# A change to a kernel

A Trainium2 kernel in Tile for eight cores. Each change is traced through the code before it is run; then its result is given, and at the end why.

## The inputs

From the reference program:

~~~python
kernel_name = 'mk_xattn_ffn_d1_seqx_r4_77a25b'
~~~

The reference program's inputs, by name, type and shape, before any split over the cores:

~~~text
x: bfloat16 [4, 1024, 256]
ctx_1024: bfloat16 [4, 154, 256]
L0_xattn_ln_m_g: bfloat16 [256]
L0_xattn_ln_m_b: bfloat16 [256]
L0_xattn_ln_l_g: bfloat16 [256]
L0_xattn_ln_l_b: bfloat16 [256]
L0_xattn_Wq: bfloat16 [256, 1024]
L0_xattn_Wkv: bfloat16 [256, 2048]
L0_xattn_Wout: bfloat16 [1024, 256]
L0_ffn_Wg: bfloat16 [256, 8]
L0_ffn_bg: bfloat16 [8]
L0_ffn_W1: bfloat16 [8, 256, 1024]
L0_ffn_b1: bfloat16 [8, 1024]
L0_ffn_W2: bfloat16 [8, 1024, 256]
L0_ffn_b2: bfloat16 [8, 256]
~~~

## The kernel

This version passes the check below.

~~~python
from contextlib import ExitStack
from concourse import mybir, bass
from concourse.replica_groups import get_cc_xor_peer_info
F32 = mybir.dt.float32
BF = mybir.dt.bfloat16
I32 = mybir.dt.int32
AF = mybir.ActivationFunctionType
ALU = mybir.AluOpType
AX = mybir.AxisListType
R_MAX, R_MIN = 1e25, 1e-30
def input_shard_spec():
    return {
        "x": (("core_a", "core_b"), None, None),
        "ctx_1024": (("core_a", "core_b"), None, None),
    }
def exact(tc, ins, xown, gbf, idn, wg, bgr, pri, w1, w2, b1f, fin):
    nc = tc.nc
    x, ctx = ins["x"], ins["ctx_1024"]
    EPS = 1e-5
    KS = [128] * 9 + [26]
    with (
        tc.sbuf_pool(name="ec", bufs=1) as cp,
        tc.sbuf_pool(name="ew", bufs=1) as wp,
        tc.psum_pool(name="es", bufs=1) as ps,
        tc.psum_pool(name="eg", bufs=2) as pg,
    ):
        src = cp.tile([128, 10, 256], BF, name="src")
        nc.vector.memset(src[:, 9, :], 0.0)
        nc.sync.dma_start(out=src[:, 0:8, :], in_=x[0].rearrange("(t p) d -> p t d", p=128))
        nc.sync.dma_start(out=src[:, 8, :], in_=ctx[0, 0:128, :])
        nc.sync.dma_start(out=src[0:26, 9, :], in_=ctx[0, 128:154, :])
        wq = cp.tile([128, 2, 1024], BF, name="wq")
        nc.sync.dma_start(out=wq[:], in_=ins["L0_xattn_Wq"].rearrange("(k p) n -> p k n", p=128))
        wkv = cp.tile([128, 2, 2048], BF, name="wkv")
        nc.sync.dma_start(out=wkv[:], in_=ins["L0_xattn_Wkv"].rearrange("(k p) n -> p k n", p=128))
        wo = cp.tile([128, 8, 256], BF, name="wo")
        nc.sync.dma_start(out=wo[:], in_=ins["L0_xattn_Wout"].rearrange("(j p) n -> p j n", p=128))
        b2 = cp.tile([8, 256], BF, name="b2")
        nc.sync.dma_start(out=b2[:], in_=ins["L0_ffn_b2"][:, :])
        def norms(n, get, dst, a, b, nm):
            mv = cp.tile([128, n, 2], F32, name=nm + "v")
            r = cp.tile([128, n], F32, name=nm + "r")
            for t in range(n):
                st = wp.tile([128, 6], F32, name="st")
                nc.vector.bn_stats(out=st[:], in_=get(t))
                nc.vector.bn_aggr(out=mv[:, t, :], in_=st[:])
            nc.gpsimd.tensor_scalar(out=r[:], in0=mv[:, :, 1], scalar1=a, scalar2=b, op0=ALU.mult, op1=ALU.add)
            nc.scalar.activation(r[:], r[:], AF.Sqrt)
            nc.vector.reciprocal(r[:], r[:])
            for t in range(n):
                nc.gpsimd.tensor_scalar(out=dst[:, t, :], in0=get(t), scalar1=mv[:, t, 0:1], scalar2=r[:, t:t + 1], op0=ALU.subtract, op1=ALU.mult)
        latT = cp.tile([128, 2, 1280], BF, name="latT")
        ownT = cp.tile([128, 2, 512], BF, name="ownT")
        xh = cp.tile([128, 12, 256], BF, name="xh")
        ch = cp.tile([128, 2, 256], BF, name="ch")
        norms(12, lambda t: src[:, t, :] if t < 8 else xown[:, t - 8, :], xh, 1.0 + EPS, EPS * EPS, "nx")
        norms(2, lambda t: src[:, 8 + t, :], ch, 1.0, EPS, "nc")
        for t in range(14):
            hat = xh[:, t, :] if t < 12 else ch[:, t - 12, :]
            dst, c0 = (ownT, (t - 8) * 128) if 8 <= t < 12 else (latT, (t if t < 8 else t - 4) * 128)
            g = pg.tile([128, 2, 128], BF, name="g")
            gi = 0 if t < 12 else 2
            for k in range(2):
                nc.tensor.transpose(g[:, k, :], hat[:, k * 128:(k + 1) * 128], idn[:])
                nc.scalar.activation(dst[:, k, c0:c0 + 128], g[:, k, :], AF.Identity, bias=gbf[:, gi + 1, k:k + 1], scale=gbf[:, gi, k:k + 1])
        OT = cp.tile([128, 8, 512], BF, name="OT")
        for j in range(8):
            KT = wp.tile([128, 1178], BF, name="KT")
            QT = wp.tile([128, 512], BF, name="QT")
            V = wp.tile([128, 10, 128], BF, name="V")
            for c0, n in ((0, 512), (512, 512), (1024, 154)):
                g = pg.tile([128, 512], F32, name="g")
                for k in range(2):
                    nc.tensor.matmul(g[:, 0:n], wkv[:, k, j * 128:(j + 1) * 128], latT[:, k, c0:c0 + n], start=(k == 0), stop=(k == 1))
                nc.scalar.copy(KT[:, c0:c0 + n], g[:, 0:n])
            g = pg.tile([128, 512], F32, name="g")
            for k in range(2):
                nc.tensor.matmul(g[:], wq[:, k, j * 128:(j + 1) * 128], ownT[:, k, :], start=(k == 0), stop=(k == 1))
            nc.scalar.copy(QT[:], g[:])
            for t0, n in ((0, 4), (4, 4), (8, 2)):
                g = pg.tile([128, 4, 128], F32, name="g")
                for t in range(n):
                    for k in range(2):
                        nc.tensor.matmul(g[:, t, :], latT[:, k, (t0 + t) * 128:(t0 + t + 1) * 128], wkv[:, k, 1024 + j * 128:1024 + (j + 1) * 128], start=(k == 0), stop=(k == 1))
                nc.scalar.copy(V[:, t0:t0 + n, :], g[:, 0:n, :])
            Or = wp.tile([128, 4, 2, 64], F32, name="Or")
            sm = wp.tile([128, 4, 2, 1], F32, name="sm")
            for i in range(2):
                hs = slice(64 * i, 64 * i + 64)
                for q in range(4):
                    S = ps.tile([128, 1178], F32, name="S")
                    for c0, n in ((0, 512), (512, 512), (1024, 154)):
                        nc.tensor.matmul(S[:, c0:c0 + n], QT[hs, q * 128:(q + 1) * 128], KT[hs, c0:c0 + n], start=True, stop=True)
                    Sb = wp.tile([128, 1178], F32, name="Sb", bufs=1)
                    nc.scalar.copy(Sb[:], S[:])
                    m = wp.tile([128, 1], F32, name="m")
                    nc.vector.reduce_max(m[:], Sb[:], axis=AX.X)
                    nc.gpsimd.tensor_scalar(out=m[:], in0=m[:], scalar1=-0.125, scalar2=None, op0=ALU.mult)
                    P = wp.tile([128, 1178], BF, name="P")
                    nc.scalar.activation(P[:], Sb[:], AF.Exp, bias=m[:], scale=0.125, accum_out=sm[:, q, i, :])
                    T = ps.tile([128, 10, 128], BF, name="T")
                    PT = wp.tile([128, 10, 128], BF, name="PT")
                    for t in range(10):
                        nc.tensor.transpose(T[0:KS[t], t, :], P[:, t * 128:t * 128 + KS[t]], idn[:])
                    nc.scalar.copy(PT[:, 0:9, :], T[:, 0:9, :])
                    nc.scalar.copy(PT[0:26, 9, :], T[0:26, 9, :])
                    O = ps.tile([128, 64], F32, name="O")
                    for t in range(10):
                        nc.tensor.matmul(O[:], PT[0:KS[t], t, :], V[0:KS[t], t, hs], start=(t == 0), stop=(t == 9))
                    nc.scalar.copy(Or[:, q, i, :], O[:])
            On = wp.tile([128, 4, 2, 64], BF, name="On")
            nc.vector.reciprocal(sm[:], sm[:])
            nc.gpsimd.tensor_tensor(On[:], Or[:], sm[:].to_broadcast([128, 4, 2, 64]), op=ALU.mult)
            g = pg.tile([128, 512], BF, name="g")
            for q in range(4):
                nc.tensor.transpose(g[:, q * 128:(q + 1) * 128], On[:, q].rearrange("p a b -> p (a b)"), idn[:])
            nc.scalar.copy(OT[:, j, :], g[:])
        x1 = cp.tile([128, 4, 256], F32, name="x1")
        def add(q, g, scale):
            y = wp.tile([128, 256], F32, name="y")
            nc.scalar.activation(y[:], g[:], AF.Copy, scale=scale)
            nc.gpsimd.tensor_tensor(x1[:, q, :], y[:], x1[:, q, :], op=ALU.add)
        nc.gpsimd.tensor_copy(x1[:], xown[:])
        for q in range(4):
            g = pg.tile([128, 256], F32, name="g")
            for j in range(8):
                nc.tensor.matmul(g[:], OT[:, j, q * 128:(q + 1) * 128], wo[:, j, :], start=(j == 0), stop=(j == 7))
            add(q, g, 1.0)
        xn = cp.tile([128, 4, 256], BF, name="xn")
        norms(4, lambda t: x1[:, t, :], xn, 1.0, EPS, "nz")
        xnT = cp.tile([128, 2, 512], BF, name="xnT")
        for k in range(2):
            g = pg.tile([128, 512], BF, name="g")
            for t in range(4):
                nc.tensor.transpose(g[:, t * 128:(t + 1) * 128], xn[:, t, k * 128:(k + 1) * 128], idn[:])
            nc.scalar.copy(xnT[:, k, :], g[:])
        ones = cp.tile([1, 128], BF, name="ones")
        nc.vector.memset(ones[:], 1.0)
        g = pg.tile([128, 4, 8], F32, name="g")
        for t in range(4):
            nc.tensor.matmul(g[:, t, :], ones[:], bgr[:], start=True, stop=False)
            for k in range(2):
                nc.tensor.matmul(g[:, t, :], xnT[:, k, t * 128:(t + 1) * 128], wg[:, k, :], start=False, stop=(k == 1))
        mx = cp.tile([128, 4, 1], F32, name="mx")
        lg = cp.tile([128, 4, 8], F32, name="lg")
        oh = cp.tile([128, 4, 8], F32, name="oh")
        ex = cp.tile([128, 4, 8], F32, name="ex")
        wt = cp.tile([128, 4, 1], F32, name="wt")
        nc.vector.reduce_max(mx[:], g[:], axis=AX.X)
        nc.vector.tensor_tensor(lg[:], g[:], mx[:].to_broadcast([128, 4, 8]), op=ALU.subtract)
        nc.scalar.activation(ex[:], lg[:], AF.Exp)
        nc.vector.reduce_sum(wt[:], ex[:], axis=AX.X)
        nc.vector.reciprocal(wt[:], wt[:])
        nc.vector.scalar_tensor_tensor(out=oh[:], in0=lg[:], scalar=0.0, in1=pri[:], op0=ALU.is_ge, op1=ALU.mult)
        nc.vector.reduce_max(mx[:], oh[:], axis=AX.X)
        nc.vector.tensor_tensor(oh[:], pri[:], mx[:].to_broadcast([128, 4, 8]), op=ALU.is_equal)
        ohb = cp.tile([128, 4, 8], BF, name="ohb")
        nc.vector.tensor_copy(ohb[:], oh[:])
        nc.vector.tensor_tensor(oh[:], oh[:], wt[:].to_broadcast([128, 4, 8]), op=ALU.mult)
        g = pg.tile([8, 512], BF, name="g")
        for t in range(4):
            nc.tensor.transpose(g[0:8, t * 128:(t + 1) * 128], ohb[:, t, :], idn[:])
        ohT = cp.tile([8, 512], BF, name="ohT")
        nc.vector.tensor_copy(ohT[:], g[:])
        for q in range(4):
            g = pg.tile([128, 256], F32, name="g")
            nc.tensor.matmul(g[:], ohT[:, q * 128:(q + 1) * 128], b2[:], start=True, stop=True)
            add(q, g, wt[:, q, :])
        for e in range(8):
            hT = wp.tile([128, 8, 512], BF, name="hT")
            for c in range(8):
                g = pg.tile([128, 512], F32, name="g")
                for k in range(2):
                    nc.tensor.matmul(g[:], w1[:, e, k, c * 128:(c + 1) * 128], xnT[:, k, :], start=(k == 0), stop=(k == 1))
                nc.scalar.activation(hT[:, c, :], g[:], AF.Silu, bias=b1f[:, e, c:c + 1])
            for q in range(4):
                g = pg.tile([128, 256], F32, name="g")
                for c in range(8):
                    nc.tensor.matmul(g[:], hT[:, c, q * 128:(q + 1) * 128], w2[:, e, c, :], start=(c == 0), stop=(c == 7))
                add(q, g, oh[:, q, e:e + 1])
        nc.gpsimd.tensor_copy(fin[:], x1[:])
def kernel(tc, ins, outs):
    nc = tc.nc
    out = outs[0][:, :, :].flatten_outer_dims()
    x, ctx = ins["x"], ins["ctx_1024"]
    with (
        tc.sbuf_pool(name="const", bufs=1) as cp,
        tc.sbuf_pool(name="work", bufs=2) as wp,
        ExitStack() as att,
    ):
        ppool = att.enter_context(tc.sbuf_pool(name="pp", bufs=4))
        ap = att.enter_context(tc.sbuf_pool(name="ap", bufs=1))
        ps = att.enter_context(tc.psum_pool(name="ps", bufs=2))
        po = att.enter_context(tc.psum_pool(name="po", bufs=1))
        pg = att.enter_context(tc.psum_pool(name="pg", bufs=2))
        def load(eng, shape, src, nm, pool=None):
            t = (pool or cp).tile(shape, BF, name=nm)
            eng.dma_start(out=t[:], in_=src)
            return t
        xs = ap.tile([128, 8, 256], BF, name="xs")
        for g in range(2):
            nc.sync.dma_start(out=xs[:, g * 4:g * 4 + 4, :], in_=x[0, g * 512:(g + 1) * 512, :].rearrange("(t p) d -> p t d", p=128))
        one = cp.tile([128, 1], F32, name="one")
        nc.vector.memset(one[:], 1.0)
        dmy = cp.tile([128, 1], F32, name="dmy")
        gb = cp.tile([128, 4, 2], BF, name="gb")
        cs = ap.tile([128, 2, 256], BF, name="cs")
        nc.scalar.dma_start(out=cs[:, 0, :], in_=ctx[0, 0:128, :])
        nc.scalar.dma_start(out=cs[0:26, 1, :], in_=ctx[0, 128:154, :])
        nc.scalar.preload_act_table_set("natural_log_exp_and_others")
        nc.scalar.activation(dmy[:], one[:], AF.Exp)
        for i, nm in enumerate(("ln_l_g", "ln_l_b", "ln_m_g", "ln_m_b")):
            eng = nc.sync if i < 2 else nc.scalar
            eng.dma_start(out=gb[:, i, :], in_=ins["L0_xattn_" + nm].rearrange("(k p) -> p k", p=128))
        pid = nc.sync.partition_id()
        own0 = nc.sync.snap((pid % 2) * 512)
        wkv = ins["L0_xattn_Wkv"].rearrange("(k p) n -> p k n", p=128)
        wk = load(nc.sync, [128, 2, 512], wkv[:, :, bass.ds(own0, 512)], "wk", ap)
        wq = load(nc.sync, [128, 2, 512], ins["L0_xattn_Wq"].rearrange("(k p) n -> p k n", p=128)[:, :, bass.ds(own0, 512)], "wq", ap)
        wv = load(nc.sync, [128, 2, 512], wkv[:, :, bass.ds(nc.sync.snap(own0 + 1024), 512)], "wv", ap)
        xown = load(nc.sync, [128, 4, 256], x[0, bass.ds(own0, 512), :].rearrange("(t p) d -> p t d", p=128), "xown")
        wo = load(nc.sync, [128, 4, 256], ins["L0_xattn_Wout"][bass.ds(own0, 512), :].rearrange("(j p) n -> p j n", p=128), "wo")
        wg = load(nc.sync, [128, 2, 8], ins["L0_ffn_Wg"].rearrange("(k p) n -> p k n", p=128), "wg")
        bgr = load(nc.sync, [1, 8], ins["L0_ffn_bg"][None, :], "bgr")
        b2 = load(nc.sync, [128, 8, 2], ins["L0_ffn_b2"].rearrange("e (c p) -> p e c", p=128), "b2")
        b1 = load(nc.sync, [128, 8, 8], ins["L0_ffn_b1"].rearrange("e (c p) -> p e c", p=128), "b1")
        b1z = cp.tile([128, 1024], BF, name="b1z")
        nc.gpsimd.memset(b1z[:], 0.0)
        nc.sync.dma_start(out=b1z[0:8, :], in_=ins["L0_ffn_b1"][:, :])
        b1f = cp.tile([128, 8, 8], F32, name="b1f")
        b2f = cp.tile([128, 8, 2], F32, name="b2f")
        w1 = cp.tile([128, 8, 2, 1024], BF, name="w1")
        w2 = cp.tile([128, 8, 8, 256], BF, name="w2")
        for e in range(8):
            nc.sync.dma_start(out=w1[:, e, :, :], in_=ins["L0_ffn_W1"][e].rearrange("(k p) n -> p k n", p=128))
            nc.sync.dma_start(out=w2[:, e, :, :], in_=ins["L0_ffn_W2"][e].rearrange("(k p) n -> p k n", p=128))
        EPS = 1e-5
        wz = cp.tile([128, 512], BF, name="wz")
        nc.vector.memset(wz[:], 0.0)
        def warm(pool, name, n, rhs=None, lhsT=None):
            z = pool.tile([128, 512], F32, name=name)
            lhsT = wz[:, 0:128] if lhsT is None else lhsT
            for _ in range(n):
                nc.tensor.matmul(z[0:lhsT.shape[1], :], lhsT, wz[:] if rhs is None else rhs, start=True, stop=True)
        warm(pg, "g", 12)
        idn = cp.tile([128, 128], BF, name="idn")
        nc.gpsimd.memset(idn[:], 0.0)
        nc.gpsimd.affine_select(out=idn[:], in_=idn[:], pattern=[[-1, 128]], compare_op=ALU.not_equal, fill=1.0, base=0, channel_multiplier=1)
        allf = cp.tile([128, 4, 8, 256], BF, name="allf")
        latT = ap.tile([128, 2, 1184], BF, name="latT")
        nc.gpsimd.memset(latT[:, :, 1178:1184], 0.0)
        V = ap.tile([128, 9, 8, 65], BF, name="V")
        Vt = ap.tile([128, 2, 2, 65], BF, name="Vt")
        mv = cp.tile([128, 10, 2], F32, name="mv")
        nc.vector.memset(mv[:, 8:10, :], 1.0)
        sd = cp.tile([128, 10], F32, name="sd")
        rs = cp.tile([128, 10], F32, name="rs")
        nmx = cp.tile([128, 10], F32, name="nmx")
        xh = ap.tile([128, 10, 256], BF, name="xh")
        gbf = cp.tile([128, 4, 2], F32, name="gbf")
        XA, XB = 1.0 + EPS, EPS * EPS
        eps = cp.tile([128, 2], F32, name="eps")
        nc.vector.memset(eps[:, 0:1], EPS)
        nc.vector.memset(eps[:, 1:2], XB)
        def lnT(t0, n, col, gi, parts):
            for t in range(t0, t0 + n):
                p = parts[t - t0]
                src = xs[:, t, :] if t < 8 else cs[0:p, t - 8, :]
                if t in (1, 5):
                    nc.scalar.activation(xh[0:p, t, :], src, AF.Identity, bias=nmx[0:p, t:t + 1], scale=rs[0:p, t:t + 1])
                    continue
                nc.vector.tensor_scalar(out=xh[0:p, t, :], in0=src, scalar1=mv[0:p, t, 0:1], scalar2=rs[0:p, t:t + 1], op0=ALU.subtract, op1=ALU.mult)
            w = sum(parts)
            tp = pg.tile([128, 2, 512], BF, name="g")
            for k in range(2):
                c = 0
                for t in range(t0, t0 + n):
                    p = parts[t - t0]
                    nc.tensor.transpose(tp[:, k, c:c + p], xh[0:p, t, k * 128:(k + 1) * 128], idn[0:p, 0:p])
                    c += p
            if t0 < 8:
                nc.scalar.activation(latT[:, 0, col:col + w], tp[:, 0, 0:w], AF.Identity, bias=gbf[:, gi + 1, 0:1], scale=gbf[:, gi, 0:1])
            for k in range(t0 < 8, 2):
                nc.vector.tensor_scalar(out=latT[:, k, col:col + w], in0=tp[:, k, 0:w], scalar1=gbf[:, gi, k:k + 1], scalar2=gbf[:, gi + 1, k:k + 1], op0=ALU.mult, op1=ALU.add)
        plan = {}
        def at(b, j, t, fn, *a):
            plan.setdefault((b, j, t), []).append(lambda: fn(*a))
        QT = [ap.tile([128, 2, 512], BF, name=f"QT{j}") for j in range(4)]
        KT = [ap.tile([128, 1184], BF, name=f"KT{j}") for j in range(4)]
        KP = []
        def kproj(j, c0, n, ev=None):
            g = pg.tile([128, 512], F32, name="g")
            for k in range(2):
                nc.tensor.matmul(g[:, 0:n], wk[:, k, j * 128:(j + 1) * 128], latT[:, k, c0:c0 + n], start=(k == 0), stop=(k == 1))
            if ev == 3:
                KP.append(g)
            elif ev is None:
                nc.vector.tensor_copy(KT[j][:, c0:c0 + n], g[:, 0:n])
            else:
                nc.scalar.copy(KT[j][:, c0:c0 + n], g[:, 0:n])
        def qproj(j, b):
            g = pg.tile([128, 512], F32, name="g")
            for k in range(2):
                nc.tensor.matmul(g[:], wq[:, k, j * 128:(j + 1) * 128], latT[:, k, bass.ds(own_pe if b else oth_pe, 512)], start=(k == 0), stop=(k == 1))
            nc.vector.tensor_copy(QT[j][:, b, :], g[:])
        def vproj(j, t0, n):
            g = pg.tile([128, 2, 128], F32, name="g")
            for t in range(n):
                for k in range(2):
                    nc.tensor.matmul(g[:, t, :], latT[:, k, (t0 + t) * 128:(t0 + t) * 128 + 128], wv[:, k, j * 128:(j + 1) * 128], start=(k == 0), stop=(k == 1))
            nc.vector.tensor_copy(V[:, t0:t0 + n, 2 * j:2 * j + 2, 0:64], g[:, 0:n, :].rearrange("p t (a b) -> p t a b", a=2))
        def vtail(h):
            g = pg.tile([128, 128], F32, name="g")
            for c in range(4):
                j = 2 * h + c // 2
                for k in range(2):
                    nc.tensor.matmul(g[32 * c:32 * c + 32, :], latT[:, k, 1152:1184], wv[:, k, j * 128:(j + 1) * 128], start=(k == 0), stop=(k == 1), skip_group_check=True, tile_position=(0, 32 * c))
            nc.vector.tensor_copy(Vt[:, h, :, 0:64], g[:].rearrange("p (a b) -> p a b", a=2))
        def hat(t):
            if t in (1, 5):
                nc.scalar.activation(xh[:, t, :], xs[:, t, :], AF.Identity, bias=nmx[:, t:t + 1], scale=rs[:, t:t + 1])
            else:
                nc.vector.tensor_scalar(out=xh[:, t, :], in0=xs[:, t, :], scalar1=mv[:, t, 0:1], scalar2=rs[:, t:t + 1], op0=ALU.subtract, op1=ALU.mult)
        def xT(g):
            tp = [ps.tile([128, 512], BF, name="S") for _ in range(2)]
            for t in (0, 2, 1, 3):
                for k in range(2):
                    nc.tensor.transpose(tp[k][:, t * 128:(t + 1) * 128], xh[:, g * 4 + t, k * 128:(k + 1) * 128], idn[:])
            return tp
        def evT(g, tp, k):
            dst = latT[:, k, g * 512:(g + 1) * 512]
            if k:
                nc.vector.tensor_scalar(out=dst, in0=tp[1][:], scalar1=gbf[:, 0, 1:2], scalar2=gbf[:, 1, 1:2], op0=ALU.mult, op1=ALU.add)
            else:
                nc.scalar.activation(dst, tp[0][:], AF.Identity, bias=gbf[:, 1, 0:1], scale=gbf[:, 0, 0:1])
        def rstd(c0, n):
            x = c0 < 8
            nc.scalar.activation(sd[:, c0:c0 + n], mv[:, c0:c0 + n, 1], AF.Ln, scale=XA if x else 1.0, bias=eps[:, 1:2] if x else eps[:, 0:1])
            nc.scalar.activation(rs[:, c0:c0 + n], sd[:, c0:c0 + n], AF.Exp, scale=-0.5)
        def rmean(c0, n):
            nc.vector.scalar_tensor_tensor(out=nmx[:, c0:c0 + n], in0=mv[:, c0:c0 + n, 0], scalar=-1.0, in1=rs[:, c0:c0 + n], op0=ALU.mult, op1=ALU.mult)
        def vfirst(t):
            z = pg.tile([128, 8, 64], F32, name="g")
            for k in range(2):
                nc.tensor.matmul(z[:], latT[:, k, t * 128:(t + 1) * 128], wv[:, k, :], start=(k == 0), stop=(k == 1))
            if t:
                nc.vector.tensor_copy(V[:, t, :, 0:64], z[:])
            else:
                nc.scalar.copy(V[:, t, :, 0:64], z[:])
        order = ExitStack()
        order.enter_context(tc.manual_schedule(engines={mybir.EngineType.PE, mybir.EngineType.DVE, mybir.EngineType.Activation}))
        ST = {}
        def bs(t):
            ST[t] = wp.tile([128, 6], F32, name="st", bufs=4)
            p = 26 if t == 9 else 128
            nc.vector.bn_stats(out=ST[t][0:p, :], in_=xs[:, t, :] if t < 8 else cs[0:p, t - 8, :])
        def ba(t):
            p = 26 if t == 9 else 128
            nc.vector.bn_aggr(out=mv[0:p, t, :], in_=ST[t][0:p, :])
        bs(0)
        for t in range(1, 5):
            bs(t)
            ba(t - 1)
        rstd(0, 4)
        nc.vector.tensor_copy(gbf[:], gb[:])
        bs(5)
        ba(4)
        rmean(0, 4)
        for t in (0, 1, 2, 3):
            hat(t)
        tp0 = xT(0)
        own_pe = nc.tensor.snap(nc.tensor.partition_id() % 2 * 512)
        oth_pe = nc.tensor.snap(512 - own_pe)
        oth_q = [oth_pe, nc.tensor.snap(oth_pe + 256)]
        evT(0, tp0, 0)
        bs(6)
        ba(5)
        evT(0, tp0, 1)
        bs(7)
        ba(6)
        ba(7)
        kproj(0, 0, 512, 3)
        rstd(4, 4)
        rmean(4, 4)
        for t in (5, 4, 6, 7):
            hat(t)
        vfirst(0)
        tp1 = xT(1)
        warm(pg, "g", 3)
        bs(8)
        bs(9)
        evT(1, tp1, 0)
        evT(1, tp1, 1)
        nc.scalar.copy(KT[0][:, 0:512], KP[0][:])
        qh = [po.tile([128, 256], F32, name=f"O{i}") for i in range(2)]
        for i in range(2):
            for k in range(2):
                nc.tensor.matmul(qh[i][:], wq[:, k, 0:128], latT[:, k, bass.ds(oth_q[i], 256)], start=(k == 0), stop=(k == 1))
        ba(8)
        ba(9)
        nc.vector.tensor_copy(QT[0][:, 0, 0:256], qh[0][:])
        nc.scalar.copy(QT[0][:, 0, 256:512], qh[1][:])
        rstd(8, 2)
        at(0, 0, 1, vfirst, 3)
        at(0, 0, 1, lnT, 8, 2, 1024, 2, [128, 26])
        nc.gpsimd.memset(V[:, :, :, 64:65], 1.0)
        nc.gpsimd.memset(Vt[:, :, :, 64:65], 1.0)
        nc.gpsimd.tensor_copy(b1f[:], b1[:])
        nc.gpsimd.tensor_copy(b2f[:], b2[:])
        pri = cp.tile([128, 4, 8], F32, name="pri")
        for e in range(8):
            nc.gpsimd.memset(pri[:, :, e:e + 1], float(8 - e))
        onb = cp.tile([128, 128], BF, name="onb")
        nc.gpsimd.memset(onb[:], 1.0)
        tri = cp.tile([128, 128], BF, name="tri")
        nc.gpsimd.memset(tri[:], 1.0)
        nc.gpsimd.affine_select(out=tri[:], in_=tri[:], pattern=[[1, 128]], compare_op=ALU.is_gt, fill=0.0, base=0, channel_multiplier=-1)
        iof = cp.tile([128, 512], mybir.dt.float16, name="iof")
        nc.gpsimd.iota(iof[:], pattern=[[1, 512]], base=0, channel_multiplier=0, allow_small_or_imprecise_dtypes=True)
        xsT = cp.tile([128, 2, 1024], BF, name="xsT")
        nc.gpsimd.memset(xsT[:, :, 512:1024], 0.0)
        ye = [cp.tile([128, 2, 512], BF, name=f"ye{i}") for i in range(2)]
        for i in range(2):
            nc.gpsimd.memset(ye[i][:], 0.0)
        OT = [[ap.tile([128, 512], BF, name=f"OT{b}{j}") for j in range(4)] for b in range(2)]
        send = ap.tile([128, 1028], BF, name="send")
        sendp = send[:, 0:1024].rearrange("p (t d) -> p t d", t=4)
        recv = ap.tile([128, 1028], BF, name="recv")
        recvp = recv[:, 0:1024].rearrange("p (t d) -> p t d", t=4)
        R = cp.tile([128, 2, 8, 4], F32, name="R")
        lim = cp.tile([128, 2, 2], F32, name="lim")
        x1 = cp.tile([128, 4, 256], F32, name="x1")
        def finT(b, j, On):
            g = pg.tile([128, 512], BF, name="g")
            for q in range(4):
                nc.tensor.transpose(g[:, q * 128:(q + 1) * 128], On[:, q, :], idn[:])
            nc.vector.tensor_copy(OT[b][j][:], g[:])
        def wout(b, hf, js, fn):
            g = pg.tile([128, 2, 256], F32, name="g")
            for qq in range(2):
                q = hf * 2 + qq
                for j in js:
                    nc.tensor.matmul(g[:, qq, :], OT[b][j][:, q * 128:(q + 1) * 128], wo[:, j, :], start=(j == js[0]), stop=(j == js[-1]))
            fn(slice(hf * 2, hf * 2 + 2), g)
        part = ap.tile([128, 4, 256], F32, name="part")
        def to_part(hs, g):
            nc.vector.tensor_copy(part[:, hs, :], g[:])
        def to_send(hs, g):
            nc.vector.tensor_tensor(sendp[:, hs, :], g[:], part[:, hs, :], op=ALU.add)
        W = []
        def pre(hf):
            if not hf:
                W.extend([pg.tile([128, 2, 256], F32, name="g") for _ in range(2)])
            for qq in range(2):
                q = hf * 2 + qq
                nc.tensor.matmul(W[hf][:, qq, :], idn[:], xown[:, q, :], start=(qq == 0), stop=False, skip_group_check=True)
                for j in range(3):
                    nc.tensor.matmul(W[hf][:, qq, :], OT[1][j][:, q * 128:(q + 1) * 128], wo[:, j, :], start=False, stop=False, skip_group_check=True)
        def limits(b):
            v = R[:, b].rearrange("p a b -> p (a b)")
            nc.vector.tensor_reduce(out=lim[:, b, 0:1], in_=v, axis=AX.X, op=ALU.max)
            nc.vector.tensor_reduce(out=lim[:, b, 1:2], in_=v, axis=AX.X, op=ALU.min)
        cb = cp.tile([128, 2, 4, 8], F32, name="cb")
        def gate_rows():
            g = pg.tile([128, 2, 4, 8], F32, name="g")
            for k in range(2):
                nc.tensor.matmul(g[:, 0], onb[:], wg[:, k:k + 1, :].to_broadcast([128, 4, 8]), start=(k == 0), stop=(k == 1))
            nc.tensor.matmul(g[:, 1], onb[0:1, :], bgr[:].unsqueeze(1).to_broadcast([1, 4, 8]), start=True, stop=True)
            nc.vector.tensor_copy(cb[:], g[:])
        def exchange():
            limits(0)
            nc.vector.memset(send[:, 1026:1028], 0.0)
            nc.vector.tensor_copy(send[:, 1024:1026], lim[:, 0, :])
            with tc.collective(replica_groups=[list(range(8))], shared_outs=[recv[:]], sems=1) as cc:
                for arm in tc.SwitchCoreId([mybir.EngineType.Pool]):
                    to = get_cc_xor_peer_info(arm.logical, 1, node_id_4=arm.node_id_4)
                    cc.remote_dma(recv[:], send[:], remote_sem=cc.sems[0], pid=to.peer_pid, routing_id=to.peer_routing_id, dma_engine_mask=to.peer_dma_mask)
                    back = get_cc_xor_peer_info(arm.logical ^ 1, 1, node_id_4=arm.node_id_4)
                    cc.wait_inc(cc.sems[0], back.peer_dma_mask.bit_count(), acquire=[recv[:]])
        vgroups = [(4, 2), (6, 2), (8, 1)]
        for n, (t0, w) in enumerate(vgroups):
            at(0, 0, 2 * n + 1, vproj, 0, t0, w)
        at(0, 0, 2, kproj, 0, 1024, 160)
        at(0, 0, 3, kproj, 1, 1024, 160)
        at(0, 0, 4, qproj, 0, 1)
        at(0, 0, 5, qproj, 1, 0)
        at(0, 0, 6, qproj, 1, 1)
        at(0, 0, 7, vtail, 0)
        for j in range(1, 4):
            for n, (t0, w) in enumerate(vgroups):
                at(1, j - 1, n + 4, vproj, j, t0, w)
            at(1, j - 1, 0, kproj, j, 512, 512)
        at(1, 0, 2, kproj, 1, 0, 512)
        at(0, 1, 2, qproj, 2, 0)
        at(0, 1, 4, kproj, 2, 1024, 160)
        at(0, 1, 5, qproj, 2, 1)
        at(0, 1, 7, kproj, 2, 0, 512)
        at(0, 2, 2, qproj, 3, 0)
        at(0, 2, 3, kproj, 3, 1024, 160)
        at(0, 2, 5, qproj, 3, 1)
        at(0, 2, 6, vtail, 1)
        at(0, 2, 8, kproj, 3, 0, 512)
        for hf in range(2):
            at(0, 3, 3 + 3 * hf, wout, 0, hf, [0, 1, 2], to_part)
            at(1, 3, 2, wout, 0, hf, [3], to_send)
            at(1, 3, 4 + 2 * hf, pre, hf)
        at(1, 3, 2, exchange)
        at(0, 3, 7, gate_rows)
        units = []
        for j in range(4):
            for b in range(2):
                units += [(b, j, t) for t in range(9)]
                if j % 2 == 0 and b == 0:
                    units.append((b, j, 9))
        St, Pt, Oa = {}, {}, {}
        def emit_s(u):
            b, j, t = u
            S = ps.tile([128, 2, 512], F32, name="S")
            St[u] = S
            if t < 9:
                for i in range(2):
                    nc.tensor.matmul(S[:, i, :], KT[j][64 * i:64 * i + 64, t * 128:t * 128 + 128], QT[j][64 * i:64 * i + 64, b, :], start=True, stop=True)
            else:
                for c in range(4):
                    jj, bb = j + c // 2, c % 2
                    for i in range(2):
                        nc.tensor.matmul(S[32 * c:32 * c + 32, i, :], KT[jj][64 * i:64 * i + 64, 1152:1184], QT[jj][64 * i:64 * i + 64, bb, :], start=True, stop=True, skip_group_check=True, tile_position=(64 * i, 32 * c))
        def av(b, j, t, P):
            O = Oa[(b, j)]
            c = 2 * (j % 2) + b
            for i in range(2):
                for q in range(4):
                    if t < 9:
                        nc.tensor.matmul(O[i][:, q, :], P[:, i, q * 128:(q + 1) * 128], V[:, t, 2 * j + i, :], start=(t == 0 and q == 0), stop=False, skip_group_check=True)
                    else:
                        nc.tensor.matmul(O[i][:, q, :], P[32 * c:32 * c + 26, i, q * 128:(q + 1) * 128], Vt[32 * c:32 * c + 26, j // 2, i, :], start=False, stop=(q == 3), skip_group_check=True, tile_position=(32 * c, 0))
        vfirst(1)
        emit_s(units[0])
        emit_s(units[1])
        kproj(0, 512, 512)
        order.close()
        vfirst(2)
        for n, u in enumerate(units):
            b, j, t = u
            if t < 9:
                P = ppool.tile([128, 2, 512], BF, name="P")
            else:
                P = wp.tile([128, 2, 512], BF, name="Pt")
                Pt[j // 2] = P
            nc.scalar.activation(P[:], St[u][:], AF.Exp, scale=0.125)
            if n + 2 < len(units):
                emit_s(units[n + 2])
            if t == 0:
                Oa[(b, j)] = [po.tile([128, 4, 65], F32, name=f"O{i}") for i in range(2)]
            if t == 0 and n:
                late = P
            elif t < 9:
                if t == 1 and n > 1:
                    av(b, j, 0, late)
                av(b, j, t, P)
            if (t == 8 and (j % 2 or b)) or t == 9:
                av(b, j, 9, Pt[j // 2])
                O = Oa[(b, j)]
                On = wp.tile([128, 4, 128], BF, name="On")
                if (b, j) == (1, 3):
                    break
                for i in range(2):
                    r = R[:, b, 2 * j + i, :].unsqueeze(2)
                    nc.vector.reciprocal(r, O[i][:, :, 64:65])
                    nc.vector.tensor_tensor(On[:, :, i * 64:(i + 1) * 64], O[i][:, :, 0:64], r.to_broadcast([128, 4, 64]), op=ALU.mult)
                nb, nj = (1, j) if b == 0 else (0, j + 1)
                plan.setdefault((nb, nj, 1), []).insert(0, lambda b=b, j=j, On=On: finT(b, j, On))
            for fn in plan.get(u, []):
                fn()
        mv2 = cp.tile([128, 4, 2], F32, name="mv2")
        sd2 = cp.tile([128, 4, 1], F32, name="sd2")
        lnv = cp.tile([128, 4, 1], F32, name="lnv")
        r2 = cp.tile([128, 4, 1], F32, name="r2")
        nm2 = cp.tile([128, 4, 1], F32, name="nm2")
        x1b = cp.tile([128, 4, 256], BF, name="x1b")
        xn = cp.tile([128, 4, 256], BF, name="xn")
        xT2 = cp.tile([128, 2, 2, 256], BF, name="xT2")
        mc = cp.tile([128, 4, 8], F32, name="mc")
        off = cp.tile([128, 4, 8], F32, name="off")
        lg = cp.tile([128, 4, 8], F32, name="lg")
        mx = cp.tile([128, 4, 1], F32, name="mx")
        oh = cp.tile([128, 4, 8], F32, name="oh")
        el = cp.tile([128, 4, 8], F32, name="el")
        ex = cp.tile([128, 4, 8], F32, name="ex")
        mp8 = cp.tile([128, 4, 1], F32, name="mp8")
        ohl = cp.tile([128, 4, 2, 8], BF, name="ohl")
        cs2 = cp.tile([128, 4, 8], F32, name="cs2")
        pos = cp.tile([128, 4, 1], F32, name="pos")
        G = cp.tile([128, 4, 512], BF, name="G")
        ci = cp.tile([1, 16], I32, name="ci")
        out_hi = cp.tile([128, 2], F32, name="out_hi")
        out_lo = cp.tile([128, 2], F32, name="out_lo")
        badv = cp.tile([128, 2], BF, name="badv")
        bad = cp.tile([1, 1], I32, name="bad")
        nbs = cp.tile([1, 1], F32, name="nbs")
        se = cp.tile([128, 4, 1], F32, name="se")
        wt = cp.tile([128, 4, 1], F32, name="wt")
        with tc.manual_schedule(engines={mybir.EngineType.PE, mybir.EngineType.DVE, mybir.EngineType.Activation}):
            for i in range(2):
                nc.vector.reciprocal(R[:, 1, 6 + i, :].unsqueeze(2), O[i][:, :, 64:65])
            nc.vector.tensor_tensor(On[:, :, 0:64], O[0][:, :, 0:64], R[:, 1, 6, :].unsqueeze(2).to_broadcast([128, 4, 64]), op=ALU.mult)
            for q in (0, 2):
                nc.vector.tensor_tensor(On[:, q:q + 2, 64:128], O[1][:, q:q + 2, 0:64], R[:, 1, 7, q:q + 2].unsqueeze(2).to_broadcast([128, 2, 64]), op=ALU.mult)
            tr = [ps.tile([128, 256], BF, name="S") for _ in range(2)]
            for q in range(4):
                nc.tensor.transpose(tr[q // 2][:, q % 2 * 128:q % 2 * 128 + 128], On[:, q, :], idn[:])
            nc.vector.tensor_copy(OT[1][3][:, 0:256], tr[0][:])
            nc.scalar.copy(OT[1][3][:, 256:512], tr[1][:])
            for q in range(4):
                nc.tensor.matmul(W[q // 2][:, q % 2, :], idn[:], recvp[:, q, :], start=False, stop=False, skip_group_check=True)
            for q in range(4):
                nc.tensor.matmul(W[q // 2][:, q % 2, :], OT[1][3][:, q * 128:(q + 1) * 128], wo[:, 3, :], start=False, stop=(q % 2 == 1), skip_group_check=True)
            warm(po, "O0", 3)
            st2 = [wp.tile([128, 6], F32, name="st", bufs=4) for _ in range(4)]
            def bs2(t):
                nc.vector.bn_stats(out=st2[t][:], in_=W[t // 2][:, t % 2, :])
            def ba2(t):
                nc.vector.bn_aggr(out=mv2[:, t, :], in_=st2[t][:])
            bs2(0)
            bs2(1)
            ba2(0)
            nc.scalar.copy(x1b[:, 2:4, :], W[1][:])
            nc.scalar.copy(x1b[:, 0:2, :], W[0][:])
            bs2(2)
            ba2(1)
            bs2(3)
            ba2(2)
            ba2(3)
            tg = {}
            for hf in (1, 0):
                tg[hf] = ps.tile([128, 2, 256], BF, name="S")
                for k in range(2):
                    for q in range(2):
                        nc.tensor.transpose(tg[hf][:, k, q * 128:(q + 1) * 128], x1b[:, hf * 2 + q, k * 128:(k + 1) * 128], idn[:])
            nc.scalar.copy(xT2[:, 1], tg[1][:])
            nc.scalar.activation(lnv[:], mv2[:, :, 1:2], AF.Ln, bias=eps[:, 0:1])
            nc.scalar.activation(r2[:], lnv[:], AF.Exp, scale=-0.5)
            nc.scalar.activation(sd2[:], lnv[:], AF.Exp, scale=0.5)
            nc.vector.tensor_tensor(mc[:], cb[:, 0], mv2[:, :, 0:1].to_broadcast([128, 4, 8]), op=ALU.mult)
            nc.vector.scalar_tensor_tensor(out=nm2[:], in0=mv2[:, :, 0:1], scalar=-1.0, in1=r2[:], op0=ALU.mult, op1=ALU.mult)
            nc.vector.tensor_copy(xT2[:, 0], tg[0][:])
            warm(po, "O0", 1)
            lgp = po.tile([128, 4, 8], F32, name="O1")
            for t in (2, 3, 0, 1):
                for k in range(2):
                    nc.tensor.matmul(lgp[:, t, :], xT2[:, t // 2, k, t % 2 * 128:t % 2 * 128 + 128], wg[:, k, :], start=(k == 0), stop=(k == 1))
            warm(po, "O0", 5)
            nc.scalar.copy(x1[:, 0:2, :], W[0][:])
            for t in (2, 3):
                nc.scalar.activation(xn[:, t, :], W[1][:, t - 2, :], AF.Identity, bias=nm2[:, t, :], scale=r2[:, t, :])
            nc.scalar.copy(x1[:, 2:4, :], W[1][:])
            nc.vector.tensor_tensor(off[:], cb[:, 1], sd2[:].to_broadcast([128, 4, 8]), op=ALU.mult)
            nc.vector.tensor_tensor(off[:], off[:], mc[:], op=ALU.subtract)
            for t in range(2):
                nc.gpsimd.tensor_scalar(out=xn[:, t, :], in0=x1[:, t, :], scalar1=mv2[:, t, 0:1], scalar2=r2[:, t, :], op0=ALU.subtract, op1=ALU.mult)
            nc.vector.tensor_tensor(lg[:], lgp[:], off[:], op=ALU.add)
            nc.vector.reduce_max(mx[:], lg[:], axis=AX.X)
            nc.vector.tensor_tensor(lg[:], lg[:], mx[:].to_broadcast([128, 4, 8]), op=ALU.subtract)
            nc.vector.scalar_tensor_tensor(out=oh[:], in0=lg[:], scalar=0.0, in1=pri[:], op0=ALU.is_ge, op1=ALU.mult)
            nc.vector.tensor_tensor(el[:], lg[:], r2[:].to_broadcast([128, 4, 8]), op=ALU.mult)
            nc.vector.reduce_max(mp8[:], oh[:], axis=AX.X)
            nc.scalar.activation(ex[:], el[:], AF.Exp)
            nc.scalar.activation(dmy[:], ex[:, 0, 0:1], AF.Silu)
            nc.vector.tensor_tensor(ohl[:, :, 0, :], pri[:], mp8[:].to_broadcast([128, 4, 8]), op=ALU.is_equal)
            nc.vector.tensor_tensor(ohl[:, :, 1, :], pri[:], mp8[:].to_broadcast([128, 4, 8]), op=ALU.is_lt)
            cum = ps.tile([128, 4, 8], F32, name="S")
            nc.tensor.matmul(cum[:], tri[:], ohl[:, :, 0, :], start=True, stop=False, skip_group_check=True)
            for t in range(3):
                nc.tensor.matmul(cum[:, t + 1:4, :], onb[:], ohl[:, t, 0:1, :].to_broadcast([128, 3 - t, 8]), start=False, stop=False, skip_group_check=True)
            for t in range(4):
                nc.tensor.matmul(cum[:], onb[:], ohl[:, t, 1:2, :].to_broadcast([128, 4, 8]), start=False, stop=(t == 3), skip_group_check=True)
            cnt = ps.tile([1, 16], F32, name="S")
            for t in range(4):
                nc.tensor.matmul(cnt[:], onb[:, 0:1], ohl[:, t, :, :].rearrange("p a b -> p (a b)"), start=(t == 0), stop=(t == 3))
            warm(po, "O0", 2)
            nc.vector.tensor_tensor(cs2[:], ohl[:, :, 0, :], cum[:], op=ALU.mult)
            nc.vector.tensor_scalar(out=ci[:, 0:8], in0=cnt[:, 0:8], scalar1=64.0, scalar2=None, op0=ALU.max)
            nc.vector.reduce_sum(pos[:], cs2[:], axis=AX.X)
            nc.vector.tensor_copy(ci[:, 8:16], cnt[:, 8:16])
            for t in range(4):
                nc.vector.tensor_scalar(out=G[:, t, :], in0=iof[:], scalar1=pos[:, t, :], scalar2=None, op0=ALU.is_equal)
            limits(1)
            nc.vector.tensor_copy(lim[:, 0, :], recv[:, 1024:1026])
            nc.vector.tensor_scalar(out=out_hi[:], in0=lim[:, :, 0], scalar1=R_MAX, scalar2=None, op0=ALU.is_gt)
            nc.vector.tensor_scalar(out=out_lo[:], in0=lim[:, :, 1], scalar1=R_MIN, scalar2=None, op0=ALU.is_lt)
            nc.vector.tensor_tensor(badv[:], out_hi[:], out_lo[:], op=ALU.add)
            gk = ps.tile([128, 512], F32, name="S")
            for t in range(4):
                nc.tensor.matmul(gk[:], xn[:, t, 0:128], G[:, t, :], start=(t == 0), stop=(t == 3))
            nc.scalar.copy(xsT[:, 0, 0:512], gk[:])
            gh = [ps.tile([128, 256], F32, name="S"), po.tile([128, 256], F32, name="O0")]
            for c in range(2):
                for t in range(4):
                    nc.tensor.matmul(gh[c][:], xn[:, t, 128:256], G[:, t, c * 256:(c + 1) * 256], start=(t == 0), stop=(t == 3))
            nbad = po.tile([1, 2], F32, name="O1")
            nc.tensor.matmul(nbad[:], onb[:, 0:1], badv[:], start=True, stop=True)
            nc.vector.tensor_copy(xsT[:, 1, 0:256], gh[0][:])
            nc.scalar.copy(xsT[:, 1, 256:512], gh[1][:])
            nc.vector.reduce_sum(se[:], ex[:], axis=AX.X)
            nc.vector.reciprocal(wt[:], se[:])
            nc.vector.reduce_sum(nbs[:], nbad[:], axis=AX.X)
            nc.vector.tensor_copy(bad[:], nbs[:])
        WHY = "a count of 0/1 rows over this core's 512 tokens lies in [0, 512]"
        def regs(eng, c0, lo):
            return nc.values_load_multi_w_load_instructions(ci[0:1, c0:c0 + 8], engines=[eng], min_val=lo, max_val=512, skip_runtime_bounds_check_because=WHY)[1]
        n_pe = regs(mybir.EngineType.PE, 0, 64)
        n_act = regs(mybir.EngineType.Activation, 0, 64)
        n_dve = regs(mybir.EngineType.DVE, 0, 64)
        s_pool = regs(mybir.EngineType.Pool, 8, 0)
        s_dve = regs(mybir.EngineType.DVE, 8, 0)
        att.close()
        mo = att.enter_context(tc.sbuf_pool(name="mo", bufs=1))
        mp = att.enter_context(tc.sbuf_pool(name="mp", bufs=2))
        hp = att.enter_context(tc.psum_pool(name="hp", bufs=2))
        yp = att.enter_context(tc.psum_pool(name="yp", bufs=1))
        gp = att.enter_context(tc.psum_pool(name="gp", bufs=2))
        yT = mo.tile([128, 2, 1024], BF, name="yT")
        GT = mo.tile([128, 4, 512], BF, name="GT")
        for e in range(0, 8, 4):
            four = range(e, e + 4)
            nc.tensor.move_shape([nc.tensor.shape_register(i) for i in four], [[(1, n_pe[i])] for i in four])
            nc.tensor.move_shape([nc.tensor.shape_register(8 + i) for i in four], [[(0, n_pe[i])] for i in four])
            nc.scalar.move_shape([nc.scalar.shape_register(i) for i in four], [[(1, n_act[i]), (512, 2)] for i in four])
            nc.vector.move_shape([nc.vector.shape_register(i) for i in four], [[(1, n_dve[i])] for i in four])
        def ffn1(e):
            if e:
                xe = mp.tile([128, 2, 512], BF, name="xe", bufs=3)
                if e == 1:
                    nc.vector.tensor_copy(xe[:], xsT[:, :, bass.ds(s_dve[e], 512)])
                else:
                    nc.gpsimd.tensor_copy(xe[:], xsT[:, :, bass.ds(s_pool[e], 512)])
            else:
                xe = xsT[:, :, 0:512]
            rp, rb, ra = nc.tensor.shape_register(e), nc.tensor.shape_register(8 + e), nc.scalar.shape_register(e)
            hT = mp.tile([128, 8, 512], BF, name="hT")
            def up(c0):
                for c in range(c0, c0 + 4, 2):
                    g = hp.tile([128, 2, 512], F32, name="h")
                    for cc in range(2):
                        cols = slice((c + cc) * 128, (c + cc + 1) * 128)
                        for k in range(2):
                            nc.tensor.matmul(g[:, cc, :].shape_from_register(rp), w1[:, e, k, cols], xe[:, k, :].shape_from_register(rp), start=(k == 0), stop=False)
                        nc.tensor.matmul(g[:, cc, :].shape_from_register(rp), b1z[:, cols], idn[:, e:e + 1].to_broadcast([128, 512]).shape_from_register(rb), start=False, stop=True)
                    nc.scalar.activation(hT[:, c:c + 2, :].shape_from_register(ra), g[:].shape_from_register(ra), AF.Silu)
            return hT, rp, up
        def ffn2(e, hT, rp):
            rv = nc.vector.shape_register(e)
            for k in range(2):
                y = yp.tile([128, 512], F32, name=f"y{k}")
                for c in range(8):
                    nc.tensor.matmul(y[:].shape_from_register(rp), w2[:, e, c, k * 128:(k + 1) * 128], hT[:, c, :].shape_from_register(rp), start=(c == 0), stop=(c == 7))
                nc.vector.tensor_scalar(out=ye[e % 2][:, k, :].shape_from_register(rv), in0=y[:].shape_from_register(rv), scalar1=b2f[:, e, k:k + 1], scalar2=None, op0=ALU.add)
            nc.vector.tensor_copy(yT[:, :, bass.ds(s_dve[e], 512)], ye[e % 2][:])
            if e < 4:
                g = gp.tile([128, 512], BF, name="gt")
                for t in range(4):
                    nc.tensor.transpose(g[:, t * 128:(t + 1) * 128], G[:, t, e * 128:(e + 1) * 128], idn[:])
                nc.vector.tensor_copy(GT[:, e, :], g[:])
        nxt = ffn1(0)
        nxt[2](0)
        nxt[2](4)
        for e in range(8):
            cur = nxt
            if e < 7:
                nxt = ffn1(e + 1)
                nxt[2](0)
            ffn2(e, *cur[:2])
            if e < 7:
                nxt[2](4)
        warm(yp, "y0", 1, rhs=ye[1][:, 1, :])
        ys = mo.tile([128, 4, 256], BF, name="ys")
        for hf in range(2):
            g = gp.tile([128, 2, 2, 128], BF, name="gt")
            for q in range(2):
                for k in range(2):
                    c0 = (hf * 2 + q) * 128
                    nc.tensor.transpose(g[:, q, k, :], yT[:, k, c0:c0 + 128], idn[:])
            if hf:
                nc.vector.tensor_copy(ys[:, hf * 2:hf * 2 + 2, :], g[:].rearrange("p a b c -> p a (b c)"))
            else:
                nc.scalar.copy(ys[:, hf * 2:hf * 2 + 2, :], g[:].rearrange("p a b c -> p a (b c)"))
        fin = cp.tile([128, 4, 256], BF, name="fin")
        warm(yp, "y1", 2, rhs=yT[:, 1, 0:512])
        for t in range(4):
            g = (gp if t % 2 else hp).tile([128, 256], F32, name="gt" if t % 2 else "h")
            for q in range(4):
                nc.tensor.matmul(g[:], GT[:, q, t * 128:(t + 1) * 128], ys[:, q, :], start=(q == 0), stop=(q == 3))
            nc.vector.scalar_tensor_tensor(out=fin[:, t, :], in0=g[:], scalar=wt[:, t, :], in1=x1[:, t, :], op0=ALU.mult, op1=ALU.add)
        att.close()
        nbad_r = nc.values_load(bad[0:1, 0:1], min_val=0, max_val=512, skip_runtime_bounds_check_because="a sum of 0/1/2 over 256 values lies in [0, 512]")
        with tc.collective(replica_groups=[list(range(8))], shared_outs=[allf[:]], sems=4, stream="gather") as cc:
            with tc.If(nbad_r > 0):
                exact(tc, ins, xown, gbf, idn, wg, bgr, pri, w1, w2, b1f, fin)
            for arm in tc.SwitchCoreId([mybir.EngineType.Pool, mybir.EngineType.SP]):
                rank = arm.logical % 8
                if rank == 0:
                    cc.wait_entry_barrier(synchronizes=[allf[:]])
                    n = sum(get_cc_xor_peer_info(arm.logical + r, r, node_id_4=arm.node_id_4).peer_dma_mask.bit_count() for r in range(1, 8))
                    for t in range(4):
                        nc.sync.dma_start(out=out[t * 128:(t + 1) * 128, :], in_=fin[:, t, :])
                        cc.wait_inc(cc.sems[t], n, acquire=[allf[:, t]])
                        nc.sync.dma_start(out=out.rearrange("(r t p) d -> t p r d", t=4, p=128)[t][:, 1:8, :], in_=allf[:, t, 1:8])
                else:
                    to = get_cc_xor_peer_info(arm.logical, rank, node_id_4=arm.node_id_4)
                    for t in range(4):
                        cc.remote_dma(allf[:, t, rank], fin[:, t, :], remote_sem=cc.sems[t], pid=to.peer_pid, routing_id=to.peer_routing_id, dma_engine_mask=to.peer_dma_mask)
~~~

## The check

Each version is built for the chip and then run in the instruction-level simulator with its race detector on. The run must end, and the outputs must be finite and agree with the reference within bounds. A version can fail by a data race, a semaphore race, a deadlock, NaN or inf, wrong values, a read of memory that it has not written, or a refusal by the build. The simulator fills memory that was never written with NaN and refuses most reads of bytes that still belong to an earlier tile. Tile gives a tile its slot at its first write; tiles of one tag take their slots in the order in which the code first writes them, while other ready work may be reordered; a deadlock over slots is found when the kernel is built. The race detector takes semaphore waits and drains, with what follows from them, as order. Queue order serves between TensorE's matmuls and transposes, except in the row-tile case below; on another engine it does not order a compute instruction's write after an earlier compute instruction's read, whatever the distance. It also counts as data races, when nothing orders them, two engines on one PSUM bank and 32-partition quadrant, reads included; two matmuls from different row tiles of one tiling mode into one bank and quadrant; and two Pool instructions in which different Q7 cores both read or both write the same 16 partitions, the cores being counted from each operand's start partition. A wait on an engine's compute instruction covers its earlier compute instructions. Most reads of SBUF or PSUM bytes last written under another tensor's name are refused, padding included.

## Change 1, to the kernel above

~~~diff
--- before.py
+++ after.py
@@ -402,7 +402,7 @@
         nc.scalar.copy(QT[0][:, 0, 256:512], qh[1][:])
         rstd(8, 2)
         at(0, 0, 1, vfirst, 3)
-        at(0, 0, 1, lnT, 8, 2, 1024, 2, [128, 26])
+        at(0, 0, 3, lnT, 8, 2, 1024, 2, [128, 26])
         nc.gpsimd.memset(V[:, :, :, 64:65], 1.0)
         nc.gpsimd.memset(Vt[:, :, :, 64:65], 1.0)
         nc.gpsimd.tensor_copy(b1f[:], b1[:])
@@ -479,13 +479,13 @@
                     cc.wait_inc(cc.sems[0], back.peer_dma_mask.bit_count(), acquire=[recv[:]])
         vgroups = [(4, 2), (6, 2), (8, 1)]
         for n, (t0, w) in enumerate(vgroups):
-            at(0, 0, 2 * n + 1, vproj, 0, t0, w)
-        at(0, 0, 2, kproj, 0, 1024, 160)
-        at(0, 0, 3, kproj, 1, 1024, 160)
-        at(0, 0, 4, qproj, 0, 1)
-        at(0, 0, 5, qproj, 1, 0)
-        at(0, 0, 6, qproj, 1, 1)
-        at(0, 0, 7, vtail, 0)
+            at(0, 0, (2, 4, 6)[n], vproj, 0, t0, w)
+        at(0, 0, 4, kproj, 0, 1024, 160)
+        at(0, 0, 5, qproj, 0, 1)
+        at(0, 0, 6, kproj, 1, 1024, 160)
+        at(0, 0, 6, qproj, 1, 0)
+        at(0, 0, 7, qproj, 1, 1)
+        at(0, 0, 8, vtail, 0)
         for j in range(1, 4):
             for n, (t0, w) in enumerate(vgroups):
                 at(1, j - 1, n + 4, vproj, j, t0, w)
~~~

### Trace

1. The diff, hunk by hunk.
 - Hunk 1: `lnT, 8, 2, 1024, 2, [128, 26]` moves from plan key (0, 0, 1) to (0, 0, 3). It touches `xh` columns 8 and 9, a `pg` tile of tag `g`, and `latT[:, :, 1024:1178]`.
 - Hunk 2, first line: `vproj` for head pair 0 moves from keys 1, 3, 5 to 2, 4, 6. It touches `V[:, 4:9, 0:2, 0:64]` and tag `g`.
 - `kproj(0, 1024, 160)` moves 2 → 4 (`KT[0][:, 1024:1184]`).
 - `qproj(0, 1)` moves 4 → 5 (`QT[0][:, 1, :]`).
 - `kproj(1, 1024, 160)` moves 3 → 6 (`KT[1][:, 1024:1184]`).
 - `qproj(1, 0)` moves 5 → 6 (`QT[1][:, 0, :]`).
 - `qproj(1, 1)` moves 6 → 7 (`QT[1][:, 1, :]`).
 - `vtail(0)` moves 7 → 8 (`Vt[:, 0]`).
 No shape, semaphore, pool or engine changes.

2. When a plan entry runs. In the unit loop the order inside trip n is: `nc.scalar.activation(P[:], St[u][:], AF.Exp, scale=0.125)`, then `emit_s(units[n + 2])`, then the `av` calls, and last `for fn in plan.get(u, []): fn()`. The first ten units are (0,0,0) to (0,0,8) and then (0,0,9), because `if j % 2 == 0 and b == 0: units.append((b, j, 9))`. So n equals t there. An entry at key t is emitted after the S matmuls of unit t+2 and before those of unit t+3. A writer for the S of unit u must therefore sit at key u−3 or lower. A writer for the `av` of unit u must sit at key u−1 or lower.

3. Does `lnT` at key 3 still come before every reader of `latT` columns 1024 and up? `vproj(0, 8, 1)` at key 6 reads columns 1024:1152. `kproj(0, 1024, 160)` at key 4 reads 1024:1184, of which 1178:1184 come from `nc.gpsimd.memset(latT[:, :, 1178:1184], 0.0)`. `kproj(1, 1024, 160)` is at 6 and `vtail(0)` at 8 reads 1152:1184. All are later in the trace. The inputs `mv`, `rs` and `cs` of columns 8 and 9 were produced by `ba(8)`, `ba(9)` and `rstd(8, 2)` before the loop. This part holds.

4. V timing. `vproj(0, 4, 2)` at key 2 precedes `av(0,0,4)` in trip 4 and reads `latT` 512:768, already written by `evT(1, ...)`. `vproj(0, 6, 2)` at key 4 precedes trip 6. `vproj(0, 8, 1)` at key 6 precedes `av(0,0,8)` in trip 8. `vfirst(3)` stays at key 1, before trip 3. Closed for units 3 to 8.

5. K for unit 8. `emit_s((0,0,8))` runs in trip 6, before that trip's plan, and reads `KT[0][..., 1024:1152]`. `kproj(0, 1024, 160)` ran at key 4, so those bytes exist. Units 4 to 7 read columns 512:1024 of `KT[0]`, written by `kproj(0, 512, 512)` before the loop.

6. The tail unit (0,0,9). Its S is emitted in trip 7 by `emit_s(units[9])`. The tail branch runs `for c in range(4): jj, bb = j + c // 2, c % 2`, with j = 0:
 - c=0: `KT[0][..., 1152:1184]` (key 4) and `QT[0][:, 0, :]` (before the loop): written.
 - c=1: `KT[0]` again and `QT[0][:, 1, :]` (key 5): written.
 - c=2: `KT[1][..., 1152:1184]` (key 6) and `QT[1][:, 0, :]` (key 6): both emitted at the end of trip 6, hence before trip 7: written.
 - c=3: `KT[1]` and `QT[1][:, 1, :]`. Its writer is now `at(0, 0, 7, qproj, 1, 1)`.
 By step 2 a writer for unit 9 must be at key 6 or lower. Key 7 is one too late.

7. Could some other line write `QT[1][:, 1, :]` earlier? The tile is `QT = [ap.tile([128, 2, 512], BF, name=f"QT{j}") for j in range(4)]`. The only writers are `nc.vector.tensor_copy(QT[j][:, b, :], g[:])` in `qproj` and the two half copies into `QT[0][:, 0, ...]`. No memset covers it. For j=1, b=1 the only call is the one at key 7. Before that, `qproj(1, 0)` gave the tile its slot but filled only the first 512 columns.

8. Could the scheduler put the write first? `order.close()` ends the manual order before the loop, so ready work may move. But dependencies follow the accesses as the code writes them: the c=3 matmul reads those bytes first, and the later `tensor_copy` is a write after that read. It is made to wait for the read, not the reverse. So on every schedule the matmul into `S[96:128, i, :]` takes 512 columns of `QT[1]` that nothing wrote.

9. What lies in those bytes? Pool `ap` opens once, after `const`, `work` and `pp`, with no earlier pool closed, so no earlier tile's data is there. They are never-written bytes, filled with NaN by the simulator. Without a refusal at the read, NaN goes through the Exp into `P` rows 96:122 and then to the `av(1, 1, 9, ...)` sums, where c = 3.

10. Remaining places. `vtail(0)` at key 8 writes `Vt[:, 0]` before trip 9's `av(0, 0, 9, Pt[0])`; the ones column comes from the Pool memset. The `j = 2` tail is untouched: `qproj(3, 1)` at (0,2,5) and `kproj(3, 1024, 160)` at (0,2,3) precede it. Tag `g` with two slots is taken and released call by call inside each plan function, each tile evacuated by its own copy, so the two or three calls at key 6 only queue up for slots.

11. Weighing. The moved V, K and `lnT` entries all land before their readers. The one entry that does not is `qproj(1, 1)`: the tail S of head pairs 0 and 1 reads `QT[1][:, 1, :]` in trip 7 just before it is written. It is certain on every schedule. The forecast is a read of memory never written; NaN downstream would be its consequence.

Verdict before the run: it reads memory that it has not written, or goes out of bounds (chance of passing: 3 in 100).

### Result

The version read memory that it had not written, or went out of bounds.

~~~text
concourse.bass_interp.WorkerFailure: Worker process crashed during simulation: 1 (exit code 1), 2 (exit code 1), 3 (exit code 1), 4 (exit code 1), 5 (exit code 1), 6 (exit code 1), 7 (exit code 1), 8 (exit code 1)
Worker 1 raised RuntimeError: Attempt to read data for sbuf tensor QT1_210 (id: 39) accessed memory that's uninitialized
(The other workers' errors are in this exception's `raised`, and on stderr.)
~~~

## Trying a fix

Steps 6 to 8 found this fault. The message's `QT1_210` is the tile `QT[1]`, whose half `QT[1][:, 1, :]` the tail S of unit (0, 0, 9) reads in trip 7, before `qproj(1, 1)` at key 7. The repair must supply that write at key 6 or lower.

~~~diff
--- before.py
+++ after.py
@@ -485,5 +485,5 @@
         at(0, 0, 6, kproj, 1, 1024, 160)
         at(0, 0, 6, qproj, 1, 0)
-        at(0, 0, 7, qproj, 1, 1)
+        at(0, 0, 6, qproj, 1, 1)
         at(0, 0, 8, vtail, 0)
         for j in range(1, 4):
~~~

With `qproj(1, 1)` at key 6, all four column tiles of the tail S in trip 7 read written halves of `QT[0]` and `QT[1]`. Key 6 then holds four calls, each taking one tag `g` tile and evacuating it before the next call's first write, so two slots suffice. No space total changes. `vtail(0)` at key 8 still precedes its reader in trip 9. A second hidden fault looks unlikely. Chance of passing: 93 in 100.

The patched version passed the check.

The pass confirms that `qproj(1, 1)` at key 6 closes the read and that no second fault was behind it; the patched version was not run on a chip. The patch cures the fault. It gives up that line's move and keeps the rest of the change. The forecast's evacuation "before the next call's first write" holds in code order only: with two slots, calls may overlap.

## Why change 1 failed

The rule comes from the code: in trip n the unit loop calls `emit_s(units[n + 2])` before `for fn in plan.get(u, []): fn()`, so what the S matmuls of unit u read must be written before the loop or by a plan entry at key u−3 or lower. Before the change `qproj(1, 1)` stood at key 6, the last key that serves the tail unit.

A chip would be harmed too (not run): the matmul takes whatever bytes lie in SBUF as queries.

The trace in hindsight. Step 6 decided it, with the trip order from step 2. Step 7 closed the doubt about another writer, and step 8 the doubt about reordering. The message settles the point that step 9 left open: the read itself is refused, so NaN never travels on. Two details are false, without effect on the verdict. Step 3 credits `cs` to `ba(8)`, `ba(9)` and `rstd(8, 2)`, which produce `mv` and `rs`; `cs` is loaded by the two `nc.scalar.dma_start` lines. Step 10 says that each plan function evacuates its own tile of tag `g`, but `pre` keeps its two `W` tiles until after the loop; the change does not touch it. That the slots of tag `g` do not deadlock is borne out by the failing version, which reached the simulation, and by the patched version with four calls at key 6. Its pass also bears out the other moved entries together, steps 3 to 5 among them.

To carry over. When projections are moved to later slots of a software-pipelined loop that emits the score matmuls two units ahead, check each writer against the trip in which its reader is emitted, and check a packed tail unit against every head and query block it gathers.
